# A change to a kernel

A Trainium2 kernel in raw Bass. Each change is traced through the code before it is run; then its result is given, and at the end why.

## The inputs

From the reference program:

~~~python
kernel_name = 'mk_gnn_ffn_d1_gnn_r64_172ed7'
~~~

The reference program's inputs, by name, type and shape:

~~~text
x: float32 [128, 768]
src: int32 [4096]
dst: int32 [4096]
L0_gnn_W1: float32 [768, 6144]
L0_gnn_a_src1: float32 [8, 768]
L0_gnn_a_dst1: float32 [8, 768]
L0_gnn_b1: float32 [6144]
L0_gnn_W2: float32 [6144, 768]
L0_gnn_a_src2: float32 [1, 768]
L0_gnn_a_dst2: float32 [1, 768]
L0_gnn_b2: float32 [768]
L0_ffn_Wg: float32 [768, 8]
L0_ffn_bg: float32 [8]
L0_ffn_W1: float32 [8, 768, 3072]
L0_ffn_b1: float32 [8, 3072]
L0_ffn_W2: float32 [8, 3072, 768]
L0_ffn_b2: float32 [8, 768]
L0_ffn_Wv: float32 [768]
L0_ffn_bv: float32 []
L0_ffn_Wm: float32 [768]
L0_ffn_bm: float32 []
L0_ffn_Wo: float32 [2, 768]
L0_ffn_bo: float32 [768]
L0_ffn_bk_scale: float32 []
~~~

## The kernel

This version passes the check below. Parts that the changes do not touch are left out, as marked.

~~~python
import concourse.bass as bass
from concourse import mybir
from contextlib import ExitStack
P = 128
N = 128
D = 768
HEADS = 8
EDGES = 4096
EXPERTS = 8
HID = 3072
KT = D // P
HB = D // 2
QU = HID // D
CAP = 64
ROUNDS = EXPERTS
RING = 9
SLOTS = 16
MOE_BYTES = SLOTS * 3 * D * 4
KEEP = 12
EPS = 1e-5
VMAX = 3.0
FCLAMP = 10.0
NEG = -1e30
FAR = 1e18
CL = 8
CH = N // CL
BACK = 32
CP = BACK + CH
GC = 4
CHUNK_SCALE = 2.3 ** -CL
GROUP = 4
SMALL = 11
GNN_HALVES = 2 * 2 * HEADS
WIDE = HID // 2
BANK = 512
CHUNKS = KT
DOWN = 2 * QU
LOADS = CHUNKS + DOWN
EARLY = 3
ATONCE = 6
WARM = (3, 5, 3, 4, 2, 2, 2, 6, 4, 4, 8, 20)
def gnn_moe_kernel(nc, x, src, dst, gw1, gas1, gad1, gb1, gw2, gas2, gad2, gb2,
                   wg, bg, w1, b1, w2, b2, wv, bv, wm, bm, wo, bo, bks, out):
    f32, f32r, bf16, i32 = mybir.dt.float32, mybir.dt.float32r, mybir.dt.bfloat16, mybir.dt.int32
    ALU, ACT = mybir.AluOpType, mybir.ActivationFunctionType
    AX = mybir.AxisListType.X
    V, S, G, T = nc.vector, nc.scalar, nc.gpsimd, nc.tensor
    ctx = ExitStack()
    with ctx:
        ctx.enter_context(nc.allow_non_contiguous_dma(reason="the gate's columns, 768 words each"))
        def sem(name):
            return ctx.enter_context(nc.semaphore(name))
        base = (nc.sbuf_base + 31) // 32 * 32
        ctx.enter_context(nc.sbuf_tensor("slab", [P, (nc.sbuf_usable_end - base - 64) // 4], f32))
        top = [base]
        def size(shape, dt):
            n = 2 if dt == bf16 else 4
            for s in shape[1:]:
                n *= s
            return (n + 31) // 32 * 32
        def place(name, shape, dt=f32):
            t = nc.alloc_sbuf_tensor_at(name, shape, dt, offset=top[0])
            top[0] += size(shape, dt)
            return t
        def region(tenants):
            first, end, got = top[0], top[0], []
            for tensors in tenants:
                top[0] = first
                got += [place(*t) for t in tensors]
                end = max(end, top[0])
            top[0] = end
            return got
        first_slot = top[0]
# ... lines 74 to 80 left out
        slot = 3 * D * 4
# ... lines 82 to 84 left out
        chunk_at = (at_att, at_h, at_h + HID * 4, 5 * slot, 5 * slot + HID * 4, 5 * slot + 2 * HID * 4)
        lower_at = (at_x, at_elu + 2 * D * 4, 0, slot, 2 * slot, 3 * slot, 4 * slot, at_elu + 5 * D * 4)
        chunks = [nc.alloc_sbuf_tensor_at(f"chunk{i}", [P, HID], f32, offset=first_slot + at)
                  for i, at in enumerate(chunk_at)]
        lowers = [nc.alloc_sbuf_tensor_at(f"lower{i}", [P, 3, D], f32, offset=first_slot + at)
                  for i, at in enumerate(lower_at)]
        assert top[0] == first_slot + MOE_BYTES
        (rows, cf_w, cf_v, cf_t, cf_m, cf_mm, cf_s, cf_x, cf_n, cf_p, cf_b, cf_y, cf_th, cf_q, cf_r, cf_a,
         cf_d, cf_c, cf_g, cf_e, cf_f, cf_pre, cf_px, cf_sx) = region([
             [("rows", [1, 2, D])],
             [("cf_w", [CP, CL + 2, 4 * (CL + 2)]), ("cf_v", [CP, CL]), ("cf_t", [CP, 4 * (CL + 2)]),
              ("cf_m", [CP, CH, 16]), ("cf_mm", [2, CH, 16]), ("cf_s", [2, CH, 4]), ("cf_x", [2, 4, 4]),
              ("cf_n", [2, CH]), ("cf_p", [CP, CH, 4]), ("cf_b", [CP, 4]), ("cf_y", [CP, CL + 1, 2, 4]),
              ("cf_th", [CP, CL + 1, 2]), ("cf_q", [CP, 3, CL, 2]), ("cf_r", [CP, CL]), ("cf_a", [CP, CL, 2]),
              ("cf_d", [CH, CL, 2]), ("cf_c", [CH, CL, 2]), ("cf_g", [CH, CL, 2]), ("cf_e", [CH, CL]),
              ("cf_f", [P, CL, 2]), ("cf_pre", [2, GC, GC, 4, 4]), ("cf_px", [2, GC, 4, 2, 4]),
              ("cf_sx", [2, GC, GC - 1, 4, 4])]])
        att2_rows, gb2_rows, wo_rows, wv_rows = region([
            [("att2_rows", [P, 2, D]), ("gb2_rows", [P, 2, D])],
            [("wo_rows", [P, 2, D]), ("wv_rows", [P, 2, D])]])
        x1 = place("x1", [P, D])
        xc, xT, upper = region([[("xc", [P, D]), ("xT", [P, KT, P])], [("upper", [P, WIDE])]])
        xn = place("xn", [P, D])
# ... lines 108 to 113 left out
             [("gathered", [P, KT, CAP]), ("biased", [P, 2, 3, 2, CAP]),
              ("hidden", [P, QU, 3, 2, CAP]), ("y_sb", [P, HB]), ("place_now", [P, CAP]),
              ("place_T", [P, P])]])
        counts = place("counts", [P, P])
        mean_row = counts
        mask_bias = place("mask_bias", [P, P])
        free_i = place("free_i", [P, P], i32)
        part_i = place("part_i", [P, 1], i32)
        free_f = place("free_f", [P, P])
        part_f = place("part_f", [P, 1])
# ... lines 124 to 126 left out
        slot_no = place("slot_no", [P, 2, CAP])
        wv_half = place("wv_half", [P, HB])
        ones = place("ones", [P, P])
        edges_i = place("edges_i", [P, 2, EDGES // P], i32)
        edges_f = place("edges_f", [P, 2, EDGES // P])
        gb1_rows = place("gb1_rows", [2 * HEADS, HB])
        gb1_T = place("gb1_T", [P, 3, 2 * HEADS])
        b1_rows = place("b1_rows", [2 * QU * EXPERTS, HB])
        b1_T = place("b1_T", [P, EXPERTS + 1, QU * KT])
        b1_over = place("b1_over", [P, EXPERTS, QU * KT])
        b2_sb = place("b2_sb", [EXPERTS, D])
        gate_w = place("gate_w", [P, KT, EXPERTS + 1])
        gate_b = place("gate_b", [P, EXPERTS + 1])
        gate_mean = place("gate_mean", [P, EXPERTS + 1])
        bv_c = place("bv_c", [P, 1])
        bk_c = place("bk_c", [P, 1])
        minus_bk = place("minus_bk", [P, 1])
# ... lines 144 to 154 left out
        hot_T = place("hot_T", [EXPERTS, P])
# ... lines 156 to 178 left out
        ps = ctx.enter_context(nc.psum_tensor("ps", [P, 8, 512], f32))
        def col(i, n=1):
            return small[:, i:i + n]
        SUM, MEAN, VAR, RSTD, MX, SS, RS = 0, 1, 2, 3, 4, 12, 20
        TOPP, VSUM, VSLOT, SCORE, VBASE, SMAX, IDX = 28, 29, 30, 31, 32, 33, 34
        gnn_in = [sem(f"gnn_in{i}") for i in range(RING)]
        first_in = [sem(f"first_in{k}") for k in range(3)]
        mean_ready, mean_spread = sem("mean_ready"), sem("mean_spread")
        moe_in = [sem(f"moe_in{i}") for i in range(LOADS)]
        up_done = sem("up_done")
        used = sem("used")
        x_based = sem("x_based")
        x_in, edges_in, small_in = sem("x_in"), sem("edges_in"), sem("small_in")
        early_in = sem("early_in")
        row_in = sem("row_in")
        spread = sem("spread")
        iota_done, pool_ones = sem("iota_done"), sem("pool_ones")
        dve_step = sem("dve_step")
        consts = sem("consts")
        var_ready, rstd_ready = sem("var_ready"), sem("rstd_ready")
# ... lines 199 to 206 left out
        att_prob, att_turned, att_ready = sem("att_prob"), sem("att_turned"), sem("att_ready")
        agg_done, elu_in, elu_exp, elu_ready = sem("agg_done"), sem("elu_in"), sem("elu_exp"), sem("elu_ready")
        h2_ready, out2_done = sem("h2_ready"), sem("out2_done")
        h2_half, dots2_half, dots2_done, x1_half = sem("h2_half"), sem("dots2_half"), sem("dots2_done"), sem("x1_half")
# ... lines 211 to 222 left out
        minus_ready, rows_scaled = sem("minus_ready"), sem("rows_scaled")
        last_dot, last_placed, ffn_scaled, x1_done = sem("last_dot"), sem("last_placed"), sem("ffn_scaled"), sem("x1_done")
# ... lines 225 to 228 left out
        def used_after(r):
            return GNN_HALVES + LOADS * r
        def blocks(t):
            return t.rearrange("p (b c) -> p b c", b=2)
        block = ctx.enter_context(nc.Block())
        @block.sync
        def _(sp):
            def gnn_half(n):
                unit, half = n // 2, n % 2
                if unit < HEADS:
                    rows_ = gw1[half * 3 * P:(half + 1) * 3 * P, unit * D:(unit + 1) * D]
                else:
                    at = (unit - HEADS) * D + half * 3 * P
                    rows_ = gw2[at:at + 3 * P, :]
                return rows_.rearrange("(k p) c -> p k c", p=P)
            sp.dma_start(x_sb[:, :], x).then_inc(x_in, 16)
            for n in range(GNN_HALVES):
                if n >= RING:
                    sp.wait_ge(used, n - RING + 1)
                if n == 0:
                    for k in range(3):
                        sp.dma_start(slots[0][:, k, :], gnn_half(0)[:, k, :]).then_inc(first_in[k], 16)
                else:
                    sp.dma_start(slots[n % RING][:, :, :], gnn_half(n)).then_inc(gnn_in[n % RING], 16)
                if n == 0:
                    for j, vectors in enumerate((gas1, gad1)):
                        sp.dma_start(early_rows[0:1, :, j, :], vectors[0:EARLY, :].unsqueeze(0)).then_inc(early_in, 16)
            def room(i):
                if i == 0:
                    sp.wait_ge(alpha_used, HEADS)
                elif i in (1, 2):
                    sp.wait_ge(alpha_used, HEADS)
                    sp.wait_ge(agg_done, 2 * HEADS)
                elif i < CHUNKS:
                    sp.wait_ge(used, 22 + i)
                elif i == CHUNKS:
                    sp.wait_ge(x_based, 1)
                    sp.wait_ge(used, 2 * HEADS + 4)
                elif i == CHUNKS + 1:
                    sp.wait_ge(used, 2 * HEADS + 10)
                elif i < LOADS - 1:
                    sp.wait_ge(used, 28 + i - CHUNKS - 2)
                else:
                    sp.wait_ge(used, GNN_HALVES)
            def load_round(r, e, first=False):
                for i in range(LOADS):
                    if first:
                        room(i)
                    else:
                        sp.wait_ge(used, used_after(r - 1) + i + 1)
                    if i < CHUNKS:
                        sp.dma_start(chunks[i][:, :], w1[e, i * P:(i + 1) * P, :]).then_inc(moe_in[i], 16)
                    else:
                        u, b = (i - CHUNKS) // 2, (i - CHUNKS) % 2
                        at = b * WIDE + u * HB
                        view = w2[e, at:at + HB, :].rearrange("(p k) c -> p k c", p=P)
                        sp.dma_start(lowers[i - CHUNKS][:, :, :], view).then_inc(moe_in[i], 16)
            load_round(0, 0, first=True)
            with sp.Fori(1, ROUNDS) as r:
                load_round(r, r)
            sp.wait_ge(route_ready, 1)
            rounds = sp.value_load(route[0:1, 0:1], min_val=ROUNDS, max_val=ROUNDS + 1)
            expert = sp.value_load(route[0:1, 1:2], min_val=0, max_val=EXPERTS - 1)
            with sp.If(rounds > ROUNDS):
                load_round(ROUNDS, expert)
            sp.end_ifs()
            sp.wait_ge(final_ready, 1)
            sp.dma_start(out, xc[:, :]).then_inc(out_done, 16)
            sp.wait_ge(out_done, 16)
        @block.gpsimd
        def _(pool):
            pairs = [(gas1[h:h + 1, :], gad1[h:h + 1, :]) for h in range(HEADS)]
            pairs += [(gas2, gad2), (gb2, gb2), (wo[0:1, :], wo[1:2, :]), (wv, bo)]
            targets = [att2_rows, gb2_rows, wo_rows, wv_rows]
            G.iota(free_i[:, :], pattern=[[1, P]], base=0, channel_multiplier=0).then_inc(iota_done, 1)
            G.iota(part_i[:, :], pattern=[[0, 1]], base=0, channel_multiplier=1).then_inc(iota_done, 1)
            G.memset(half_pow[:, :], -0.5).then_inc(pool_ones, 1)
            places = [early_rows[0:1, i, :, :] for i in range(EARLY)]
            places += [rows[0:1, :, :], att2_rows[0:1, :, :], gb2_rows[0:1, :, :], rows[0:1, :, :],
                       early_rows[0:1, EARLY - 1, :, :]] + [rows[0:1, :, :]] * (len(pairs) - HEADS)
            def fetch(i, landed):
                for j in range(2):
                    pool.dma_start(places[i][:, j, :], pairs[i][j]).then_inc(landed, 16)
            for i in range(EARLY, ATONCE):
                fetch(i, row_in)
            pool.wait_ge(var_ready, 1)
            pool.wait_ge(pool_ones, 1)
            G.tensor_tensor(col(RSTD), col(VAR), half_pow[:, :], ALU.pow).then_inc(rstd_ready, 1)
            pool.wait_ge(early_in, 32)
            def spread_pair(i):
                if i >= EARLY:
                    pool.wait_ge(row_in, 32 * (max(i, HEADS - 1 if i >= ATONCE else ATONCE - 1) - EARLY + 1))
                if 2 <= i < HEADS:
                    pool.wait_ge(alpha_used, i - 1)
                target = att_rows[:, i % 2, :, :] if i < HEADS else targets[i - HEADS][:, :, :]
                n = 1 if i == HEADS + 1 else 2
                G.partition_broadcast(target[:, 0:n, :].rearrange("p a c -> p (a c)"),
                                      places[i][:, 0:n, :].rearrange("p a c -> p (a c)")).then_inc(spread, 1)
                following = {EARLY: (ATONCE, ATONCE + 1), ATONCE: (HEADS,)}.get(i, (i + 1,) if i >= HEADS else ())
                for later_pair in following:
                    if later_pair < len(pairs):
                        pool.wait_ge(spread, i + 1)
                        fetch(later_pair, row_in)
            for i in range(HEADS + 2):
                spread_pair(i)
            pool.wait_ge(var_ready, 2)
            G.tensor_tensor(col(RSTD), col(VAR), half_pow[:, :], ALU.pow).then_inc(rstd_ready, 1)
            spread_pair(HEADS + 2)
            spread_pair(HEADS + 3)
            pool.wait_ge(spread, len(pairs))
            G.memset(cf_w[:, 0:2, :], 0.0).then_inc(cf_init, 1)
            G.memset(cf_s[:, 0, :], 0.0).then_inc(cf_init, 1)
            G.memset(cf_d[:, :, 1], -1.0)
            pool.wait_ge(cf_init, 2)
            for at in range(2):
                for row, sign in ((0, 1.0), (1, 1.0), (2, -1.0), (3, -1.0)):
                    first = 4 * row + 2 * at + row % 2
                    G.memset(cf_w[:, at, first::16], sign)
            G.memset(cf_s[:, 0, 0:1], 1.0 / FAR)
            G.memset(cf_s[:, 0, 2:3], 1.0).then_inc(cf_init, 1)
            pool.wait_ge(rows_scaled, 1)
            G.tensor_tensor(x1[:, :], x1[:, :], wv_rows[:, 1, :], ALU.add).then_inc(x1_done, 1)
        @block.scalar
        def _(act):
            act.dma_start(edges_i[:, 0, :], src.rearrange("(p j) -> p j", p=P)).then_inc(edges_in, 16)
            act.dma_start(edges_i[:, 1, :], dst.rearrange("(p j) -> p j", p=P)).then_inc(edges_in, 16)
            for target, view in (
                    (gb1_rows[:, :], gb1.rearrange("(g c) -> g c", c=HB)),
                    (b1_rows[:, :], b1.rearrange("e (g c) -> (e g) c", c=HB)),
                    (b2_sb[:, :], b2),
                    (gate_w[:, :, 0:EXPERTS], wg.rearrange("(k p) e -> p k e", p=P)),
                    (gate_w[:, :, EXPERTS:EXPERTS + 1], wm.rearrange("(k p) e -> p k e", p=P)),
                    (gate_b[:, 0:EXPERTS], bg.to_broadcast([P, EXPERTS])),
# ... lines 362 to 365 left out
                    (wv_half[CAP:P, :], wv[:, HB:D].to_broadcast([CAP, HB]))):
                act.dma_start(target, view).then_inc(small_in, 16)
            def take_head(h):
                act.wait_ge(used, 2 * (h + 1))
                b = 2 * (h % 2)
                S.activation(blocks(h_sb[:, h, :]), ps[:, b:b + 2, 0:HB], ACT.Identity,
                             scale=col(RSTD)).then_inc(h_ready, 1)
            def exponents(a, n):
                act.wait_ge(att_shift, a + 1)
                S.activation(att_p[:, 0:n, :], att_e[:, 0:n, :], ACT.Exp).then_inc(att_exp, 1)
            def elu_exponent(k):
                act.wait_ge(elu_in, k + 1)
                S.activation(elu_e[:, k % 2, :, :], elu_e[:, k % 2, :, :], ACT.Exp).then_inc(elu_exp, 1)
            act.wait_ge(rstd_ready, 1)
            for h in range(3):
                take_head(h)
            act.wait_ge(bias_done, 1)
            S.copy(gb1_T[:, :, :].rearrange("p k g -> p (k g)"), ps[:, 4, 0:HEADS * KT])
            S.copy(b1_T[:, 0:EXPERTS, :].rearrange("p e (g k) -> p k (e g)", k=3),
# ... lines 385 to 406 left out
            S.activation(xc[:, :], x1[:, :], ACT.Square, bias=col(MEAN), accum_out=col(SS)).then_inc(squares, 1)
            act.wait_ge(gate_in, 1)
            S.activation(prob[:, :], prob[:, :], ACT.Exp)
            S.activation(col(SCORE), logit[:, EXPERTS:EXPERTS + 1], ACT.Exp, scale=-1.0).then_inc(gate_exp, 1)
            S.preload_act_table(ACT.Gelu_apprx_tanh)
            act.wait_ge(hot_turned, 1)
            S.copy(hot_T[:, :], ps[0:EXPERTS, 7, 0:P]).then_inc(hot_T_ready, 1)
            def round_(r, first=False):
                def take_upper(s):
                    act.wait_ge(up_done, 3 * r + s + 1)
                    S.copy(upper[:, s * BANK:(s + 1) * BANK], ps[:, s, 0:BANK]).then_inc(upper_ready, 1)
                def gelu(q):
                    act.wait_ge(biased_ready, QU * r + q + 1)
                    S.activation(hidden[:, q, :, :, :], biased[:, q % 2, :, :, :],
                                 ACT.Gelu_apprx_tanh).then_inc(gelu_done, 1)
                if not first:
                    take_y(r)
                act.wait_ge(place_turned, r + 1)
                S.copy(place_T[:, :], ps[:, 5, HB:512]).then_inc(place_T_ready, 1)
                for s in range(3):
                    take_upper(s)
                for q in range(QU):
                    gelu(q)
            def take_y(n):
                act.wait_ge(used, used_after(n))
                S.copy(y_sb[:, :], ps[:, 4, 0:HB]).then_inc(y_ready, 1)
            round_(0, first=True)
            act.wait_ge(spread, HEADS + 4)
            act.wait_ge(minus_ready, 1)
            S.activation(wo_rows[:, 0, :], wo_rows[:, 0, :], ACT.Identity, scale=bk_c[:, :])
            S.activation(wo_rows[:, 1, :], wo_rows[:, 1, :], ACT.Identity, scale=minus_bk[:, :])
            S.activation(wv_rows[:, 1, :], wv_rows[:, 1, :], ACT.Identity, scale=bk_c[:, :]).then_inc(rows_scaled, 1)
            act.wait_ge(route_ready, 1)
            rounds = act.value_load(route[0:1, 0:1], min_val=ROUNDS, max_val=ROUNDS + 1)
            with act.Fori(1, rounds) as r:
                round_(r)
            act.wait_ge(last_dot, 1)
            take_y(rounds)
        @block.vector
        def _(dve):
            steps = [0]
            def step(ins):
                steps[0] += 1
                ins.then_inc(dve_step, 1)
                dve.wait_ge(dve_step, steps[0])
# ... lines 452 to 463 left out
            def take_mean(i):
                V.tensor_scalar(col(MEAN), col(SUM), 1.0 / D, None, ALU.mult).then_inc(mean_ready, 1)
                dve.wait_ge(mean_ready, i)
            def normalise(source, i):
                V.tensor_scalar(xc[:, :], source[:, :], col(MEAN), None, ALU.subtract).then_inc(xc_ready, 1)
                dve.wait_ge(xc_ready, i)
                step(V.tensor_tensor_reduce(out=xn[:, :], in0=xc[:, :], in1=xc[:, :], scale=1.0, scalar=0.0,
                                            op0=ALU.mult, op1=ALU.add, accum_out=col(SS)))
                V.tensor_scalar(col(VAR), col(SS), 1.0 / D, EPS, ALU.mult, ALU.add).then_inc(var_ready, 1)
            def take_xT():
                dve.wait_ge(mean_spread, 1)
                step(V.tensor_copy(mean_row[:, :], ps[:, 4, 0:P]))
                for half in range(2):
                    dve.wait_ge(xT_done, half + 1)
                    V.tensor_tensor(xT[:, 3 * half:3 * half + 3, :],
                                    ps[:, 5 + half, 0:HB].rearrange("p (k t) -> p k t", k=3),
                                    mean_row[:, :].unsqueeze(1).to_broadcast([P, 3, P]),
                                    ALU.subtract).then_inc(xT_first, 1)
# ... lines 482 to 488 left out
            def hot_edges(c):
                if c:
                    dve.wait_ge(hot_used, c)
                for j, target in ((0, src_hot), (1, dst_hot)):
                    last = V.tensor_tensor(target[:, :, :], free_f[:, :].unsqueeze(1).to_broadcast([P, 8, P]),
                                           edges_f[:, j, 8 * c:8 * c + 8].unsqueeze(2).to_broadcast([P, 8, P]),
                                           ALU.is_equal)
                last.then_inc(hot_ready, 1)
            def centre_gate():
                dve.wait_ge(gate_sums, 1)
                step(V.tensor_scalar(gate_mean[:, :], ps[:, 6, 0:EXPERTS + 1], 1.0 / D, None, ALU.mult))
                V.tensor_tensor(gate_w[:, :, :], gate_w[:, :, :],
                                gate_mean[:, :].unsqueeze(1).to_broadcast([P, KT, EXPERTS + 1]),
                                ALU.subtract).then_inc(gate_centred, 1)
            def take_counts():
                dve.wait_ge(hot_used, 4)
                V.tensor_copy(counts[:, :], ps[:, 7, 0:P])
                step(V.tensor_scalar(mask_bias[:, :], ps[:, 7, 0:P], 0.0, NEG, ALU.is_equal, ALU.mult))
            def head_alpha(h):
                dve.wait_ge(h_ready, h + 1)
                dve.wait_ge(spread, h + 1)
                for j in range(2):
                    dot = V.tensor_tensor_reduce(out=xc[:, :], in0=h_sb[:, h, :], in1=att_rows[:, h % 2, j, :],
                                                 scale=1.0, scalar=0.0, op0=ALU.mult, op1=ALU.add,
                                                 accum_out=alpha[:, j, h:h + 1])
                    if j == 0:
                        step(dot)
                dot.then_inc(alpha_used, 1)
                dve.wait_ge(alpha_used, h + 1)
            def attention(a, n, dst_alpha, turned_at):
                R = ps[:, 4, 0:n * P].rearrange("p (h s) -> p h s", h=n)
# ... lines 520 to 534 left out
            def elu(k):
                shape = [P, 3, P]
                y, e = elu_y[:, k % 2, :, :], elu_e[:, k % 2, :, :]
                dve.wait_ge(agg_done, k + 1)
                if k >= 2:
                    dve.wait_ge(elu_ready, k - 1)
                step(V.tensor_tensor(y, ps[:, 5 + k % 2, 0:HB].rearrange("p (j t) -> p j t", j=3),
                                     gb1_T[:, :, k].unsqueeze(2).to_broadcast(shape), ALU.add))
                V.tensor_scalar(e, y, 0.0, None, ALU.min).then_inc(elu_in, 1)
                step(V.tensor_scalar(y, y, 0.0, None, ALU.max))
                if k % 8:
                    elu_out(k - 1)
            def elu_out(k):
                dve.wait_ge(elu_exp, k + 1)
                V.scalar_tensor_tensor(out=eluT[:, 3 * k:3 * k + 3, :], in0=elu_e[:, k % 2, :, :], scalar=-1.0,
                                       in1=elu_y[:, k % 2, :, :], op0=ALU.add, op1=ALU.add).then_inc(elu_ready, 1)
# ... lines 551 to 596 left out
            def dot2(j, b):
                return V.tensor_tensor_reduce(out=xn[:, b * HB:(b + 1) * HB], in0=ps[:, b, 0:HB],
                                              in1=att2_rows[:, j, b * HB:(b + 1) * HB], scale=1.0, scalar=0.0,
                                              op0=ALU.mult, op1=ALU.add, accum_out=alpha2[:, j, b:b + 1])
# ... lines 601 to 670 left out
            def take_gathered(r_done, bank):
                dve.wait_ge(gather_done, r_done)
                view = ps[:, bank, 0:HB].rearrange("p (k j) -> p k j", k=KT)
                V.tensor_copy(gathered[:, :, :], view).then_inc(gathered_ready, 1)
# ... lines 675 to 689 left out
            def take_threshold():
                dve.wait_ge(thr_done, 1)
                step(V.tensor_scalar(keep[:, :], col(SCORE), ps[:, 3, HB:HB + 1], None, ALU.is_ge))
                V.tensor_scalar(own_step[:, :], step_mask[:, :], keep[:, :], None, ALU.mult)
            def round_(r, first=False):
                def add_bias(q):
                    dve.wait_ge(turned, QU * r + q + 1)
                    if not (first and q < 2):
                        dve.wait_ge(gelu_done, QU * r + q - 1)
                    V.tensor_tensor(biased[:, q % 2, :, :, :],
                                    ps[:, q, 0:HB].rearrange("p (k b j) -> p k b j", k=3, b=2),
                                    b1_T[:, bass.ds(r, 1), :]
                                    .rearrange("p o (b q k) -> p q k (o b)", b=2, q=QU)[:, q]
                                    .unsqueeze(3).to_broadcast([P, 3, 2, CAP]),
                                    ALU.add).then_inc(biased_ready, 1)
                dve.wait_ge(place_turned, r + 1)
                V.tensor_scalar(place_top[:, :], slot_no[:, :, :].rearrange("p a j -> p (a j)"),
                                rank[:, bass.ds(r + 1, 1)], col(TOPP), ALU.is_equal, ALU.mult)
                V.tensor_scalar(place_now[:, :], slot_no[:, 0, :], rank[:, bass.ds(r + 1, 1)], None,
                                ALU.is_equal).then_inc(place_ready, 1)
                add_bias(0)
                add_bias(1)
                take_gathered(r + 2, 5)
                add_bias(2)
                if first:
                    take_threshold()
                add_bias(3)
            round_(0, first=True)
            dve.wait_ge(route_ready, 1)
            rounds = dve.value_load(route[0:1, 0:1], min_val=ROUNDS, max_val=ROUNDS + 1)
            with dve.Fori(1, rounds) as r:
                round_(r)
            dve.wait_ge(spread, HEADS + 4)
            V.tensor_tensor_reduce(out=blocks(xc[:, :]), in0=ps[:, 6:8, 0:HB], in1=blocks(wv_rows[:, 0, :]),
                                   scale=1.0, scalar=0.0, op0=ALU.mult, op1=ALU.add,
                                   accum_out=col(VSUM)).then_inc(first_dot, 1)
            dve.wait_ge(first_dot, 1)
            V.tensor_scalar(col(VBASE), col(VSUM), bv_c[:, :], None, ALU.add)
            dve.wait_ge(used, used_after(rounds))
            V.tensor_tensor_reduce(out=xc[:, 0:HB], in0=ps[:, 4, 0:HB], in1=wv_half[:, :], scale=1.0,
                                   scalar=0.0, op0=ALU.mult, op1=ALU.add, accum_out=col(VSLOT)).then_inc(last_dot, 1)
# ... lines 731 to 803 left out
                                 own_step[:, :].unsqueeze(2).to_broadcast([P, CL, 2]), ALU.mult))
            step(V.reduce_sum(feats[:, :], cf_f[:, :, :].rearrange("p j c -> p c j"), AX))
            step(V.tensor_scalar(feats[:, :], feats[:, :], FCLAMP, -FCLAMP, ALU.min, ALU.max))
            dve.wait_ge(scattered, rounds)
            step(V.scalar_tensor_tensor(out=blocks(xc[:, :]), in0=blocks(wo_rows[:, 0, :]), scalar=feats[:, 0:1],
                                        in1=ps[:, 6:8, 0:HB], op0=ALU.mult, op1=ALU.add))
            V.scalar_tensor_tensor(out=xc[:, :], in0=wo_rows[:, 1, :], scalar=feats[:, 1:2], in1=xc[:, :],
                                   op0=ALU.mult, op1=ALU.add).then_inc(final_ready, 1)
        @block.tensor
        def _(pe):
            def turn_x_half(source, half):
                for k in range(3):
                    c = (3 * half + k) * P
                    last = T.transpose(ps[:, 5 + half, k * P:(k + 1) * P], source[:, c:c + P], ident[:, :])
                last.then_inc(xT_done, 1)
            def stay_warm(n, bank=7):
                for _ in range(n):
                    T.matmul(ps[:, bank, 0:P], ident[:, :], ident[:, :], start=True, stop=True)
# ... lines 822 to 831 left out
            def raw_ready(n):
                pe.wait_ge(gnn_in[n % RING], 16 * (n // RING + (1 if n % RING else 0)))
            def head_up(h, halves=(0, 1)):
                if h >= 2 and 0 in halves:
# ... lines 836 to 850 left out
            def scores(a, n, source):
                if a:
                    pe.wait_ge(att_ready, a)
                for h in range(n):
                    last = T.matmul(ps[:, 4, h * P:(h + 1) * P], source(h).to_broadcast([P, P]), ident[:, :],
                                    start=True, stop=True)
                last.then_inc(att_scores, 1)
            def turn_weights(a, n, first):
                pe.wait_ge(att_prob, a + 1)
                for h in range(n):
                    last = T.transpose(ps[:, 4, first + h * P:first + (h + 1) * P], att_p[:, h, :], ident[:, :])
                last.then_inc(att_turned, 1)
            def aggregate(k):
                h = k // 2
                pe.wait_ge(att_ready, h // GROUP + 1)
                if k >= 2:
                    pe.wait_ge(elu_in, k - 1)
                for j in range(3):
                    c = HB * (k % 2) + j * P
                    last = T.matmul(ps[:, 5 + k % 2, j * P:(j + 1) * P], h_sb[:, h, c:c + P],
                                    att_T[:, h % GROUP, :], start=True, stop=True)
                last.then_inc(agg_done, 1)
            def head_down(h, halves=(0, 1)):
                for half in halves:
                    pe.wait_ge(elu_ready, 2 * h + half + 1)
                    n = 2 * (HEADS + h) + half
                    raw_ready(n)
                    for k in range(3):
                        for b in range(2):
                            last = T.matmul(ps[:, b, 0:HB], eluT[:, KT * h + 3 * half + k, :],
                                            slots[n % RING][:, k, b * HB:(b + 1) * HB],
                                            start=(h == 0 and half == 0 and k == 0),
                                            stop=(h == HEADS - 1 and half == 1 and k == 2))
                    last.then_inc(used, 1)
# ... lines 885 to 900 left out
            def turn_biases():
                pe.wait_ge(small_in, 16 * SMALL)
                for k in range(3):
                    T.transpose(ps[:, 4, 16 * k:16 * (k + 1)], gb1_rows[:, k * P:(k + 1) * P], ident[0:16, 0:16])
                for k in range(3):
                    last = T.transpose(ps[:, 4, 192 + 64 * k:256 + 64 * k], b1_rows[:, k:HB:3], ident[0:64, 0:64])
                last.then_inc(bias_done, 1)
            def count_edges(c):
                pe.wait_ge(hot_ready, c + 1)
                for j in range(8):
                    last = T.matmul(ps[:, 7, 0:P], dst_hot[:, j, :], src_hot[:, j, :],
                                    start=(c == 0 and j == 0), stop=False)
                if c == 3:
                    last = T.matmul(ps[:, 7, 0:P], ident_b[:, :], ident_b[:, :], start=False, stop=True)
                last.then_inc(hot_used, 1)
# ... lines 916 to 1002 left out
            def gather(bank):
                for k in range(KT):
                    last = T.matmul(ps[:, bank, k * CAP:(k + 1) * CAP], xn[:, k * P:(k + 1) * P],
                                    place_now[:, :], start=True, stop=True)
                last.then_inc(gather_done, 1)
# ... lines 1008 to 1013 left out
            def first_ffn():
                pe.wait_ge(hot_T_ready, 1)
                for b in range(2):
                    T.matmul(ps[:, 6 + b, 0:HB], hot_T[:, :], b2_sb[:, b * HB:(b + 1) * HB],
                             start=True, stop=True)
            def round_(r, first=False):
                def up(k):
                    pe.wait_ge(moe_in[k], 16 * (r + 1))
                    for s in range(3):
                        for b in range(2):
                            at = b * WIDE + s * BANK
                            last = T.matmul(ps[b * CAP:(b + 1) * CAP, s, 0:BANK], gathered[:, k, :],
                                            chunks[k][:, at:at + BANK], start=(k == 0), stop=(k == KT - 1))
                        if k == KT - 1 and s < 2:
                            last.then_inc(up_done, 1)
                    if k == KT - 1:
                        last.then_inc(up_done, 1)
                    else:
                        last.then_inc(used, 1)
                def turn_upper(q):
                    pe.wait_ge(upper_ready, 3 * r + min(q + 1, 3))
                    for k in range(3):
                        last = T.transpose(ps[:, q, k * P:(k + 1) * P], upper[:, q * HB + k:(q + 1) * HB:3],
                                           ident[:, :])
                        if q == 0 and k == 0:
                            last.then_inc(used, 1)
                    last.then_inc(turned, 1)
                def down(q):
                    pe.wait_ge(gelu_done, QU * r + q + 1)
                    for b in range(2):
                        i = 2 * q + b
                        pe.wait_ge(moe_in[CHUNKS + i], 16 * (r + 1))
                        for k in range(3):
                            for c in range(2):
                                last = T.matmul(ps[c * CAP:(c + 1) * CAP, 4, 0:HB], hidden[:, q, k, b, :],
                                                lowers[i][:, k, c * HB:(c + 1) * HB],
                                                start=(i == 0 and k == 0), stop=(i == DOWN - 1 and k == 2))
                        last.then_inc(used, 1)
                pe.wait_ge(gathered_ready, r + 1)
                up(0)
# ... lines 1054 to 1082 left out
            def scatter(n):
                pe.wait_ge(y_ready, n)
                for b in range(2):
                    last = T.matmul(ps[:, 6 + b, 0:HB], place_T[b * CAP:(b + 1) * CAP, :],
                                    y_sb[b * CAP:(b + 1) * CAP, :], start=False, stop=True,
                                    skip_group_check=True)
                last.then_inc(scattered, 1)
# ... lines 1090 to 1097 left out
            T.matmul(ps[0:CP, 2, 0:CL], to_forward[:, :], v_steps[:, :], start=True, stop=False)
            T.matmul(ps[0:CP, 2, 0:CL], to_back[:, :], v_steps[:, ::-1], start=False, stop=True).then_inc(v_turned, 1)
            pe.wait_ge(first_dot, 1)
            pe.wait_ge(x1_done, 1)
            for b in range(2):
                T.matmul(ps[:, 6 + b, 0:HB], ident[:, :], x1[:, b * HB:(b + 1) * HB], start=False, stop=True,
                         skip_group_check=True)
            scatter(rounds)
            stay_warm(WARM[10], 0)
            pe.wait_ge(cf_ready, 1)
# ... lines 1108 to 1116 left out
            T.matmul(ps[0:CH, 5, 0:2 * CL].rearrange("p (j c) -> p j c", j=CL), turn_back[:, :],
                     cf_a[:, ::-1, :], start=False, stop=True).then_inc(cf_moved, 1)
            pe.wait_ge(cf_ready, 4)
            T.matmul(ps[:, 5, 0:2 * CL], to_nodes[:, :], cf_g[:, :, :].rearrange("p j c -> p (j c)"),
                     start=True, stop=True).then_inc(cf_moved, 1)
_SHAPES = {
# ... lines 1123 to 1130 left out
def kernel(**inputs):
# ... lines 1132 to 1137 left out
    for name, shape in _SHAPES.items():
        a = _np.ascontiguousarray(inputs[name]).reshape(shape)
        arrays[f"in_{name}"] = a
        args.append(nc.dram_tensor(f"in_{name}", shape, _mybir.dt.from_np(a.dtype), kind="ExternalInput").ap())
    out = nc.dram_tensor("out", (N, D), _mybir.dt.float32, kind="ExternalOutput").ap()
# ... lines 1143 to 1146 left out
~~~

## The check

Each version is built for the chip and then run in the instruction-level simulator with its race detector on. The run must end, and the outputs must be finite and agree with the reference within bounds. A version can fail by a data race, a semaphore race, a deadlock, NaN or inf, wrong values, a read of memory that it has not written, or a refusal by the build. The simulator fills memory that was never written with NaN and refuses most reads of bytes that still belong to an earlier tile. The race detector takes semaphore waits and drains, with what follows from them, as order. Queue order serves between TensorE's matmuls and transposes, except in the row-tile case below; on another engine it does not order a compute instruction's write after an earlier compute instruction's read, whatever the distance. It also counts as data races, when nothing orders them, two engines on one PSUM bank and 32-partition quadrant, reads included; two matmuls from different row tiles of one tiling mode into one bank and quadrant; and two Pool instructions in which different Q7 cores both read or both write the same 16 partitions, the cores being counted from each operand's start partition. A wait on an engine's compute instruction covers its earlier compute instructions. Most reads of SBUF or PSUM bytes last written under another tensor's name are refused, padding included.

## Change 1, to the kernel above

~~~diff
--- before.py
+++ after.py
@@ -29,7 +29,8 @@
 GC = 4
 CHUNK_SCALE = 2.3 ** -CL
 GROUP = 4
-SMALL = 11
+SMALL = 12
+BO_ROW = 32
 GNN_HALVES = 2 * 2 * HEADS
 WIDE = HID // 2
 BANK = 512
@@ -89,19 +90,33 @@
         lowers = [nc.alloc_sbuf_tensor_at(f"lower{i}", [P, 3, D], f32, offset=first_slot + at)
                   for i, at in enumerate(lower_at)]
         assert top[0] == first_slot + MOE_BYTES
-        (rows, cf_w, cf_v, cf_t, cf_m, cf_mm, cf_s, cf_x, cf_n, cf_p, cf_b, cf_y, cf_th, cf_q, cf_r, cf_a,
-         cf_d, cf_c, cf_g, cf_e, cf_f, cf_pre, cf_px, cf_sx) = region([
-             [("rows", [1, 2, D])],
-             [("cf_w", [CP, CL + 2, 4 * (CL + 2)]), ("cf_v", [CP, CL]), ("cf_t", [CP, 4 * (CL + 2)]),
+        after_moe = top[0]
+        lowers_on = [nc.alloc_sbuf_tensor_at(f"lower_on{i}", [P, 3, D], f32, offset=first_slot + chunk_at[4 + i])
+                     for i in range(2)] + lowers[0:6]
+        top[0] = first_slot + lower_at[6]
+        wo_rows = place("wo_rows", [P, 2, D])
+        wv_row = place("wv_row", [P, D])
+        top[0] = first_slot + lower_at[7]
+        tail_tiles = [("cf_w", [CP, CL + 2, 4 * (CL + 2)]), ("cf_v", [CP, CL]), ("cf_t", [CP, 4 * (CL + 2)]),
               ("cf_m", [CP, CH, 16]), ("cf_mm", [2, CH, 16]), ("cf_s", [2, CH, 4]), ("cf_x", [2, 4, 4]),
               ("cf_n", [2, CH]), ("cf_p", [CP, CH, 4]), ("cf_b", [CP, 4]), ("cf_y", [CP, CL + 1, 2, 4]),
               ("cf_th", [CP, CL + 1, 2]), ("cf_q", [CP, 3, CL, 2]), ("cf_r", [CP, CL]), ("cf_a", [CP, CL, 2]),
               ("cf_d", [CH, CL, 2]), ("cf_c", [CH, CL, 2]), ("cf_g", [CH, CL, 2]), ("cf_e", [CH, CL]),
               ("cf_f", [P, CL, 2]), ("cf_pre", [2, GC, GC, 4, 4]), ("cf_px", [2, GC, 4, 2, 4]),
-              ("cf_sx", [2, GC, GC - 1, 4, 4])]])
-        att2_rows, gb2_rows, wo_rows, wv_rows = region([
+              ("cf_sx", [2, GC, GC - 1, 4, 4])]
+        (cf_w, cf_v, cf_t, cf_m, cf_mm, cf_s, cf_x, cf_n, cf_p, cf_b, cf_y, cf_th, cf_q, cf_r, cf_a,
+         cf_d, cf_c, cf_g, cf_e, cf_f, cf_pre, cf_px, cf_sx) = [place(*t) for t in tail_tiles]
+        assert top[0] <= first_slot + lower_at[7] + slot
+        top[0] = after_moe
+        (rows, gb1_rows, b1_rows, counts, mask_bias, free_i, edges_i, edges_f, extra1) = region([
+            [("rows", [1, 2, D]), ("gb1_rows", [2 * HEADS, HB]), ("b1_rows", [2 * QU * EXPERTS, HB]),
+             ("counts", [P, P]), ("mask_bias", [P, P]), ("free_i", [P, P], i32),
+             ("edges_i", [P, 2, EDGES // P], i32), ("edges_f", [P, 2, EDGES // P])],
+            [("extra1", [P, HID])]])
+        att2_rows, gb2_rows, extra0 = region([
             [("att2_rows", [P, 2, D]), ("gb2_rows", [P, 2, D])],
-            [("wo_rows", [P, 2, D]), ("wv_rows", [P, 2, D])]])
+            [("extra0", [P, HID])]])
+        chunks_on = [extra0, extra1] + chunks[0:4]
         x1 = place("x1", [P, D])
         xc, xT, upper = region([[("xc", [P, D]), ("xT", [P, KT, P])], [("upper", [P, WIDE])]])
         xn = place("xn", [P, D])
@@ -114,10 +129,7 @@
              [("gathered", [P, KT, CAP]), ("biased", [P, 2, 3, 2, CAP]),
               ("hidden", [P, QU, 3, 2, CAP]), ("y_sb", [P, HB]), ("place_now", [P, CAP]),
               ("place_T", [P, P])]])
-        counts = place("counts", [P, P])
         mean_row = counts
-        mask_bias = place("mask_bias", [P, P])
-        free_i = place("free_i", [P, P], i32)
         part_i = place("part_i", [P, 1], i32)
         free_f = place("free_f", [P, P])
         part_f = place("part_f", [P, 1])
@@ -127,14 +139,10 @@
         slot_no = place("slot_no", [P, 2, CAP])
         wv_half = place("wv_half", [P, HB])
         ones = place("ones", [P, P])
-        edges_i = place("edges_i", [P, 2, EDGES // P], i32)
-        edges_f = place("edges_f", [P, 2, EDGES // P])
-        gb1_rows = place("gb1_rows", [2 * HEADS, HB])
         gb1_T = place("gb1_T", [P, 3, 2 * HEADS])
-        b1_rows = place("b1_rows", [2 * QU * EXPERTS, HB])
         b1_T = place("b1_T", [P, EXPERTS + 1, QU * KT])
         b1_over = place("b1_over", [P, EXPERTS, QU * KT])
-        b2_sb = place("b2_sb", [EXPERTS, D])
+        b2_sb = place("b2_sb", [BO_ROW + 1, D])
         gate_w = place("gate_w", [P, KT, EXPERTS + 1])
         gate_b = place("gate_b", [P, EXPERTS + 1])
         gate_mean = place("gate_mean", [P, EXPERTS + 1])
@@ -185,6 +193,7 @@
         first_in = [sem(f"first_in{k}") for k in range(3)]
         mean_ready, mean_spread = sem("mean_ready"), sem("mean_spread")
         moe_in = [sem(f"moe_in{i}") for i in range(LOADS)]
+        lead_in = [sem("lead_in0"), sem("lead_in1")]
         up_done = sem("up_done")
         used = sem("used")
         x_based = sem("x_based")
@@ -192,6 +201,7 @@
         early_in = sem("early_in")
         row_in = sem("row_in")
         spread = sem("spread")
+        end_rows_in, end_spread = sem("end_rows_in"), sem("end_spread")
         iota_done, pool_ones = sem("iota_done"), sem("pool_ones")
         dve_step = sem("dve_step")
         consts = sem("consts")
@@ -270,21 +280,35 @@
                     sp.wait_ge(used, 28 + i - CHUNKS - 2)
                 else:
                     sp.wait_ge(used, GNN_HALVES)
-            def load_round(r, e, first=False):
+            def second_room(i):
+                if i == 0:
+                    sp.wait_ge(x_based, 1)
+                    sp.wait_ge(dots2_done, 2)
+                elif i == 1:
+                    sp.wait_ge(att_prob, 3)
+                    sp.wait_ge(spread, HEADS + 2)
+                else:
+                    sp.wait_ge(used, used_after(0) + i - 1)
+            def load_round(r, e, first=False, second=False):
+                upper_homes, lower_homes = (chunks, lowers) if first else (chunks_on, lowers_on)
                 for i in range(LOADS):
                     if first:
                         room(i)
+                    elif second:
+                        second_room(i)
                     else:
                         sp.wait_ge(used, used_after(r - 1) + i + 1)
+                    landed = lead_in[i] if first and i < 2 else moe_in[i]
                     if i < CHUNKS:
-                        sp.dma_start(chunks[i][:, :], w1[e, i * P:(i + 1) * P, :]).then_inc(moe_in[i], 16)
+                        sp.dma_start(upper_homes[i][:, :], w1[e, i * P:(i + 1) * P, :]).then_inc(landed, 16)
                     else:
                         u, b = (i - CHUNKS) // 2, (i - CHUNKS) % 2
                         at = b * WIDE + u * HB
                         view = w2[e, at:at + HB, :].rearrange("(p k) c -> p k c", p=P)
-                        sp.dma_start(lowers[i - CHUNKS][:, :, :], view).then_inc(moe_in[i], 16)
+                        sp.dma_start(lower_homes[i - CHUNKS][:, :, :], view).then_inc(moe_in[i], 16)
             load_round(0, 0, first=True)
-            with sp.Fori(1, ROUNDS) as r:
+            load_round(1, 1, second=True)
+            with sp.Fori(2, ROUNDS) as r:
                 load_round(r, r)
             sp.wait_ge(route_ready, 1)
             rounds = sp.value_load(route[0:1, 0:1], min_val=ROUNDS, max_val=ROUNDS + 1)
@@ -298,8 +322,8 @@
         @block.gpsimd
         def _(pool):
             pairs = [(gas1[h:h + 1, :], gad1[h:h + 1, :]) for h in range(HEADS)]
-            pairs += [(gas2, gad2), (gb2, gb2), (wo[0:1, :], wo[1:2, :]), (wv, bo)]
-            targets = [att2_rows, gb2_rows, wo_rows, wv_rows]
+            pairs += [(gas2, gad2), (gb2, gb2)]
+            targets = [att2_rows, gb2_rows]
             G.iota(free_i[:, :], pattern=[[1, P]], base=0, channel_multiplier=0).then_inc(iota_done, 1)
             G.iota(part_i[:, :], pattern=[[0, 1]], base=0, channel_multiplier=1).then_inc(iota_done, 1)
             G.memset(half_pow[:, :], -0.5).then_inc(pool_ones, 1)
@@ -333,9 +357,10 @@
                 spread_pair(i)
             pool.wait_ge(var_ready, 2)
             G.tensor_tensor(col(RSTD), col(VAR), half_pow[:, :], ALU.pow).then_inc(rstd_ready, 1)
-            spread_pair(HEADS + 2)
-            spread_pair(HEADS + 3)
-            pool.wait_ge(spread, len(pairs))
+            pool.wait_ge(used, used_after(0) + LOADS)
+            for j in range(2):
+                pool.dma_start(wo_rows[0:1, j, :], wo[j:j + 1, :]).then_inc(end_rows_in, 16)
+            pool.dma_start(wv_row[0:1, :], wv).then_inc(end_rows_in, 16)
             G.memset(cf_w[:, 0:2, :], 0.0).then_inc(cf_init, 1)
             G.memset(cf_s[:, 0, :], 0.0).then_inc(cf_init, 1)
             G.memset(cf_d[:, :, 1], -1.0)
@@ -346,8 +371,10 @@
                     G.memset(cf_w[:, at, first::16], sign)
             G.memset(cf_s[:, 0, 0:1], 1.0 / FAR)
             G.memset(cf_s[:, 0, 2:3], 1.0).then_inc(cf_init, 1)
-            pool.wait_ge(rows_scaled, 1)
-            G.tensor_tensor(x1[:, :], x1[:, :], wv_rows[:, 1, :], ALU.add).then_inc(x1_done, 1)
+            pool.wait_ge(end_rows_in, 48)
+            G.partition_broadcast(wo_rows[:, :, :].rearrange("p a c -> p (a c)"),
+                                  wo_rows[0:1, :, :].rearrange("p a c -> p (a c)")).then_inc(end_spread, 1)
+            G.partition_broadcast(wv_row[:, :], wv_row[0:1, :]).then_inc(end_spread, 1)
         @block.scalar
         def _(act):
             act.dma_start(edges_i[:, 0, :], src.rearrange("(p j) -> p j", p=P)).then_inc(edges_in, 16)
@@ -355,7 +382,8 @@
             for target, view in (
                     (gb1_rows[:, :], gb1.rearrange("(g c) -> g c", c=HB)),
                     (b1_rows[:, :], b1.rearrange("e (g c) -> (e g) c", c=HB)),
-                    (b2_sb[:, :], b2),
+                    (b2_sb[0:EXPERTS, :], b2),
+                    (b2_sb[BO_ROW:BO_ROW + 1, :], bo),
                     (gate_w[:, :, 0:EXPERTS], wg.rearrange("(k p) e -> p k e", p=P)),
                     (gate_w[:, :, EXPERTS:EXPERTS + 1], wm.rearrange("(k p) e -> p k e", p=P)),
                     (gate_b[:, 0:EXPERTS], bg.to_broadcast([P, EXPERTS])),
@@ -431,15 +459,14 @@
                 act.wait_ge(used, used_after(n))
                 S.copy(y_sb[:, :], ps[:, 4, 0:HB]).then_inc(y_ready, 1)
             round_(0, first=True)
-            act.wait_ge(spread, HEADS + 4)
-            act.wait_ge(minus_ready, 1)
-            S.activation(wo_rows[:, 0, :], wo_rows[:, 0, :], ACT.Identity, scale=bk_c[:, :])
-            S.activation(wo_rows[:, 1, :], wo_rows[:, 1, :], ACT.Identity, scale=minus_bk[:, :])
-            S.activation(wv_rows[:, 1, :], wv_rows[:, 1, :], ACT.Identity, scale=bk_c[:, :]).then_inc(rows_scaled, 1)
             act.wait_ge(route_ready, 1)
             rounds = act.value_load(route[0:1, 0:1], min_val=ROUNDS, max_val=ROUNDS + 1)
             with act.Fori(1, rounds) as r:
                 round_(r)
+            act.wait_ge(end_spread, 1)
+            act.wait_ge(minus_ready, 1)
+            S.activation(wo_rows[:, 0, :], wo_rows[:, 0, :], ACT.Identity, scale=bk_c[:, :])
+            S.activation(wo_rows[:, 1, :], wo_rows[:, 1, :], ACT.Identity, scale=minus_bk[:, :]).then_inc(rows_scaled, 1)
             act.wait_ge(last_dot, 1)
             take_y(rounds)
         @block.vector
@@ -719,8 +746,8 @@
             rounds = dve.value_load(route[0:1, 0:1], min_val=ROUNDS, max_val=ROUNDS + 1)
             with dve.Fori(1, rounds) as r:
                 round_(r)
-            dve.wait_ge(spread, HEADS + 4)
-            V.tensor_tensor_reduce(out=blocks(xc[:, :]), in0=ps[:, 6:8, 0:HB], in1=blocks(wv_rows[:, 0, :]),
+            dve.wait_ge(end_spread, 2)
+            V.tensor_tensor_reduce(out=blocks(xc[:, :]), in0=ps[:, 6:8, 0:HB], in1=blocks(wv_row[:, :]),
                                    scale=1.0, scalar=0.0, op0=ALU.mult, op1=ALU.add,
                                    accum_out=col(VSUM)).then_inc(first_dot, 1)
             dve.wait_ge(first_dot, 1)
@@ -804,6 +831,7 @@
                                  own_step[:, :].unsqueeze(2).to_broadcast([P, CL, 2]), ALU.mult))
             step(V.reduce_sum(feats[:, :], cf_f[:, :, :].rearrange("p j c -> p c j"), AX))
             step(V.tensor_scalar(feats[:, :], feats[:, :], FCLAMP, -FCLAMP, ALU.min, ALU.max))
+            dve.wait_ge(rows_scaled, 1)
             dve.wait_ge(scattered, rounds)
             step(V.scalar_tensor_tensor(out=blocks(xc[:, :]), in0=blocks(wo_rows[:, 0, :]), scalar=feats[:, 0:1],
                                         in1=ps[:, 6:8, 0:HB], op0=ALU.mult, op1=ALU.add))
@@ -1014,16 +1042,22 @@
             def first_ffn():
                 pe.wait_ge(hot_T_ready, 1)
                 for b in range(2):
-                    T.matmul(ps[:, 6 + b, 0:HB], hot_T[:, :], b2_sb[:, b * HB:(b + 1) * HB],
+                    T.matmul(ps[:, 6 + b, 0:HB], hot_T[:, :], b2_sb[0:EXPERTS, b * HB:(b + 1) * HB],
                              start=True, stop=True)
             def round_(r, first=False):
+                upper_homes, lower_homes = (chunks, lowers) if first else (chunks_on, lowers_on)
                 def up(k):
-                    pe.wait_ge(moe_in[k], 16 * (r + 1))
+                    if k >= 2:
+                        pe.wait_ge(moe_in[k], 16 * (r + 1))
+                    elif first:
+                        pe.wait_ge(lead_in[k], 16)
+                    else:
+                        pe.wait_ge(moe_in[k], 16 * r)
                     for s in range(3):
                         for b in range(2):
                             at = b * WIDE + s * BANK
                             last = T.matmul(ps[b * CAP:(b + 1) * CAP, s, 0:BANK], gathered[:, k, :],
-                                            chunks[k][:, at:at + BANK], start=(k == 0), stop=(k == KT - 1))
+                                            upper_homes[k][:, at:at + BANK], start=(k == 0), stop=(k == KT - 1))
                         if k == KT - 1 and s < 2:
                             last.then_inc(up_done, 1)
                     if k == KT - 1:
@@ -1046,7 +1080,7 @@
                         for k in range(3):
                             for c in range(2):
                                 last = T.matmul(ps[c * CAP:(c + 1) * CAP, 4, 0:HB], hidden[:, q, k, b, :],
-                                                lowers[i][:, k, c * HB:(c + 1) * HB],
+                                                lower_homes[i][:, k, c * HB:(c + 1) * HB],
                                                 start=(i == 0 and k == 0), stop=(i == DOWN - 1 and k == 2))
                         last.then_inc(used, 1)
                 pe.wait_ge(gathered_ready, r + 1)
@@ -1098,9 +1132,11 @@
             T.matmul(ps[0:CP, 2, 0:CL], to_forward[:, :], v_steps[:, :], start=True, stop=False)
             T.matmul(ps[0:CP, 2, 0:CL], to_back[:, :], v_steps[:, ::-1], start=False, stop=True).then_inc(v_turned, 1)
             pe.wait_ge(first_dot, 1)
-            pe.wait_ge(x1_done, 1)
             for b in range(2):
                 T.matmul(ps[:, 6 + b, 0:HB], ident[:, :], x1[:, b * HB:(b + 1) * HB], start=False, stop=True,
+                         skip_group_check=True)
+                T.matmul(ps[:, 6 + b, 0:HB], bk_c[BO_ROW:BO_ROW + 1, 0:1].to_broadcast([1, P]),
+                         b2_sb[BO_ROW:BO_ROW + 1, b * HB:(b + 1) * HB], start=False, stop=True,
                          skip_group_check=True)
             scatter(rounds)
             stay_warm(WARM[10], 0)
~~~

### Trace

1. The hunks, in the diff's order.
 - `SMALL` becomes 12 and `BO_ROW = 32` is added.
 - `wo_rows` and `wv_row` move into `lowers[6]`'s slot, and the cf tiles into `lowers[7]`'s. `extra0` overlays `att2_rows`/`gb2_rows`. `extra1` overlays `rows`, `gb1_rows`, `b1_rows`, `counts`, `mask_bias`, `free_i` and the edge tiles.
 - `chunks_on = [extra0, extra1] + chunks[0:4]`. `lowers_on` is two tiles on the homes of chunks 4 and 5, then `lowers[0:6]`.
 - `b2_sb` grows to 33 partitions. Semaphores `lead_in`, `end_rows_in` and `end_spread` are added.
 - SP gains `second_room` and a separate round 1. Pool loads and spreads the end rows after `used` 46. ACT's scaling of `wo_rows` moves behind its loop.
 - DVE waits on `end_spread` and `rows_scaled`. PE uses the new homes, waits on `lead_in`, and adds bk*bo by a K=1 matmul in place of Pool's add to `x1`.

2. Space. The cf tiles sum to 7776 bytes, which fits the 9216-byte slot. `wo_rows` plus `wv_row` is 6144+3072 = 9216, exactly one slot. The first tenants of `extra1`'s region sum to 6144+1536+1536+3*512+2*256 = 11264, so that region is 12288. Net change: 12288 - 7776 (old cf region) - 5120 (tiles moved in) = -608 bytes. It fits.

3. Do the new homes overlap each other? `chunk_at` and `lower_at` tile the 16 slots without overlap: 147456 bytes. A `lower_on` of 9216 bytes sits inside a 12288-byte chunk home. Each new name is written whole by its own DMA before PE reads it. `lowers[6]` and `lowers[7]` are read only in round 0. Clean.

4. Are old tenants finished when round 1 writes? `extra0` waits for `x_based` 1 and `dots2_done` 2; their increments lie in left-out lines. `extra1` waits for `att_prob` 3 and `spread` 10. The tenth spread is the last read of `rows`, and the third attention follows the mask, the edges and the bias transposes in the printed helpers. Nothing printed contradicts either wait.

5. When does a round 1 load overwrite a round 0 home? `used` is 32 before the MoE rounds. In round 0, up(0)..up(4) raise it to 33..37, the first transpose to 38, and the eight downs to 46. `sp.wait_ge(used, used_after(0) + i - 1)` gives i=2: 33, so up(0) has released chunk 0. For i=6 it gives 37 (chunk 4 free), for i=7 it gives 38 (chunk 5 free), and for i=13 it gives 44, when the sixth down has released `lowers[5]`. The bytes are protected.

6. Does the same wait protect the semaphores? Round 0 load i, for i>=2, is sent with `landed = moe_in[i]`, and so is round 1 load i. PE's round 0 wait is `pe.wait_ge(moe_in[k], 16 * (r + 1))`, that is 16, before up(k). Take i=2. SP may issue round 1's load 2 at `used` 33, once up(0) is done. PE's wait for `moe_in[2] >= 16` comes before up(2), and up(2)'s own increment takes `used` to 35. No printed line makes SP wait for round 0's load 2 to land, nor for PE to pass that wait.

7. So both DMAs can be outstanding on `moe_in[2]`. In the Trainium skill's page on DMA, completion is not FIFO per issuing engine. It adds that with two DMAs in flight on one semaphore, early engine completions of the later one can fill the count of the earlier. A wait of 16 can then pass on, say, 10 increments of round 0's load and 6 of round 1's. Could slot release order them indirectly? Distinct destinations, chunk 2 for round 0 and chunk 0 for round 1, add no order.

8. A middle and the last trip. For i=7, round 1's load goes out at `used` 38, while the wait on `moe_in[7]` for down 1 (`pe.wait_ge(moe_in[CHUNKS + i], ...)`) precedes the increment to 40. For i=13 it goes out at 44, and the round 0 wait on `moe_in[13]` precedes the increment to 46. The two-load lead exists for every i from 2 to 13. `lead_in` splits the rounds only for i of 0 and 1. Lines 1054 to 1082 of `round_` are left out; the printed `up` and `down` place their waits at each use.

9. Steady rounds: round 2 load i waits for `used_after(1) + i + 1`, after round 1's use i, so after its wait. The counts agree: `moe_in[0]` is 16*r in round r>=1, the others 16*(r+1). The unordered window is between rounds 0 and 1.

10. The end rows. Pool waits for `used` 46, so round 0's downs 6 and 7 are done before `wo_rows`, `wv_row` and the cf memsets land. `end_rows_in` is awaited at its full 48. ACT waits for `end_spread` 1 and DVE for 2. The final DVE read of `wo_rows` is closed by `dve.wait_ge(rows_scaled, 1)`.

11. The bias matmul. The stationary `bk_c[32:33]` broadcast to [1, P] and the moving `b2_sb[32:33]` both start at partition 32, a legal row start. The small DMAs count 6+4+1 = 11, plus bo makes 12. The row-0 tile of `first_ffn` in the same banks is separated by the wait on `first_dot`. bk*bo reaches all 128 rows once, as the removed `x1` addition did, and after the VSUM dot as before. Its arithmetic stands.

12. Weighing. No cycle shows: Pool's wait for 46 depends only on round 0, and the moved ACT waits follow the loop. The fault is in steps 6 to 8: round 1 increments of `moe_in[2..13]` are unordered with PE's round 0 waits on them. That lack of order holds on every schedule; stale weights would be only a possible result of it. The forecast is a semaphore race.

Verdict before the run: it fails with a semaphore race (chance of passing: 9 in 100).

### Result

The version failed with a semaphore race.

~~~text
SemaphoreRace: PE (I-1933) waits for semaphore $116 moe_in2 >= 16, which can be met by SP (I-261) (incremented it to 16) and also by SP (I-292) (incremented it to 32): on hardware the wait may pass after either.
~~~

## Trying a fix

Steps 6 to 8 already found it: `moe_in[2]`, the message's `$116 moe_in2`, takes SP I-261 (to 16, round 0) and I-292 (to 32, round 1) with nothing ordering I-292 after PE's wait I-1933. The repair needs each semaphore to follow its home, because `second_room` orders only reuse of homes.

~~~diff
--- before.py
+++ after.py
@@ -299,5 +299,5 @@
                     else:
                         sp.wait_ge(used, used_after(r - 1) + i + 1)
-                    landed = lead_in[i] if first and i < 2 else moe_in[i]
+                    landed = (moe_in if first else lead_in + moe_in)[i]
                     if i < CHUNKS:
                         sp.dma_start(upper_homes[i][:, :], w1[e, i * P:(i + 1) * P, :]).then_inc(landed, 16)
@@ -306,5 +306,5 @@
                         at = b * WIDE + u * HB
                         view = w2[e, at:at + HB, :].rearrange("(p k) c -> p k c", p=P)
-                        sp.dma_start(lower_homes[i - CHUNKS][:, :, :], view).then_inc(moe_in[i], 16)
+                        sp.dma_start(lower_homes[i - CHUNKS][:, :, :], view).then_inc(landed, 16)
             load_round(0, 0, first=True)
             load_round(1, 1, second=True)
@@ -1047,11 +1047,10 @@
             def round_(r, first=False):
                 upper_homes, lower_homes = (chunks, lowers) if first else (chunks_on, lowers_on)
+                arrivals = moe_in if first else lead_in + moe_in
                 def up(k):
-                    if k >= 2:
-                        pe.wait_ge(moe_in[k], 16 * (r + 1))
-                    elif first:
-                        pe.wait_ge(lead_in[k], 16)
+                    if first or k >= 2:
+                        pe.wait_ge(arrivals[k], 16 * (r + 1))
                     else:
-                        pe.wait_ge(moe_in[k], 16 * r)
+                        pe.wait_ge(arrivals[k], 16 * r)
                     for s in range(3):
                         for b in range(2):
@@ -1077,5 +1076,5 @@
                     for b in range(2):
                         i = 2 * q + b
-                        pe.wait_ge(moe_in[CHUNKS + i], 16 * (r + 1))
+                        pe.wait_ge(arrivals[CHUNKS + i], 16 * (r + 1))
                         for k in range(3):
                             for c in range(2):
~~~

Round 1's load i now raises `moe_in[i - 2]`, after `used` shows that round 0's use i-2, and so its wait, is past. `lead_in` counts 16*r from round 1; the shifted semaphores count 16*(r+1). Later rounds wait for the preceding use of the same home. No semaphore is added. The risk is a second fault behind this one: the left-out uses of `extra0` and `extra1`, the end rows or the K=1 matmul. Passing is more likely than not. Chance of passing: 69 in 100.

The patched version passed the check.

The run confirms that the race is gone and that the shifted counts hold in the simulator; the patched version was not run on a chip. The patch cures the fault and gives up no overlap or part of the change.

"The repair needs each semaphore to follow its home" is too strong: fresh semaphores for round 0 would serve too. "Round 1's load i now raises `moe_in[i - 2]`" holds from i = 2; loads 0 and 1 raise `lead_in`.

## Why change 1 failed

An increment that a wait did not count is safe when it is ordered after that wait or after the increments that the wait counted. In round 0's wait on `moe_in[2]`, round 1's increment was ordered after neither, and the race detector reports that. The Trainium skill's DMA page gives the reason. Before the change, `used_after(r - 1) + i + 1` put each load behind use i of the round before, and so behind the wait on it.

A chip is exposed: the page reports stale reads on trn2 from this pattern. With round 0's load partly landed, PE could read old bytes of `chunks[2]`. For this kernel that is not run.

The trace in hindsight. Steps 6 and 7 decided it, and they hold: the two-load lead at `used` 33 against 35, then one semaphore serving both DMAs. Recounted: 11264 bytes, 7776, -608, 147456, and `used` 33 to 37, 38, 46. Step 7's "10 increments of round 0's load and 6 of round 1's" is possible, since both loads have 128 partitions and so 16 engines each. Step 9 has a false detail: it gives 16*r in round r>=1 to `moe_in[0]` alone, but `moe_in[1]` is 16*r too, because round 0's load 1 raises `lead_in[1]`; its conclusion stands. The order in which `round_` calls `up`, `turn_upper` and `down` lies in the left-out lines 1054 to 1082, so the `used` values of steps 5 to 8 and the patch's argument lean on it. Step 4 rested on left-out increments of `x_based`, `dots2_done` and `att_prob`, the last of which it did not name, step 3 on left-out offsets, and step 11's count of 4 small DMAs on left-out lines. The patched version keeps the new homes, the end rows and the bias matmul unchanged and passes, which settles those doubts for the simulator only.

To carry over. When a load is allowed to be issued before the consumer's wait for the previous load on the same semaphore, check for each index that the later load's increments are ordered after that wait or after the increments which that wait counts; otherwise give the two loads different semaphores. That the destination bytes are free is a separate check.
